# A change to a kernel

A Trainium2 kernel in raw Bass. Each change is traced through the code before it is run; then its result is given, and at the end why.

## The inputs

The reference program's inputs, by name, type and shape:

~~~text
x: float32 [128, 64, 128]
adj: int32 [128, 64, 64]
L0_gnn_W: float32 [128, 128]
L0_gnn_a: float32 [1, 256]
L0_ffn_Wq_pk: float32 [128, 1024]
L0_ffn_pk_keys: float32 [2, 128, 8, 64]
L0_ffn_Wq: float32 [128, 1024]
L0_ffn_keys_table: float32 [131072, 128]
L0_ffn_values_table: float32 [131072, 128]
L0_ffn_Wo: float32 [1024, 128]
L1_gnn_W_msg: float32 [128, 128]
L1_gnn_W_upd: float32 [128, 128]
L1_gnn_bias: float32 [128]
L1_ffn_attention_mask: float32 [8, 1, 1, 2048]
L1_ffn_wr: float32 [128, 1]
L1_ffn_br: float32 [1]
L1_ffn_w1: float32 [128, 512]
L1_ffn_b1: float32 [512]
L1_ffn_w2: float32 [512, 128]
L1_ffn_b2: float32 [128]
~~~

## The kernel

This version passes the check below. Parts that the changes do not touch are left out, as marked.

~~~python
from contextlib import ExitStack
import numpy as np
import concourse.bass as bass
from concourse import mybir
ALU = mybir.AluOpType
ACT = mybir.ActivationFunctionType
AX = mybir.AxisListType
F32 = mybir.dt.float32
U32 = mybir.dt.uint32
U8 = mybir.dt.uint8
I32 = mybir.dt.int32
P = 128
G = 64
D = 128
H = 8
TOPK = 16
NKEY = 128
DK = 64
HID = 512
HC = HID // P
KEPT = 31
SLOTS = 4
ROW_GROUPS = ((0, 5), (5, 11), (11, TOPK))
NG = len(ROW_GROUPS)
SIDE_HEAD = H - 1
SIDE = 5
SIDE_GROUPS = ((SIDE, 9), (9, 13), (13, TOPK))
ROW_BYTES = 2 * D * 4
SP_FETCHES = ([(j, q, q + 32) for j in (0, 1) for q in range(0, P, 32)]
              + [(4, 0, 32), (4, 32, 64), (4, 64, 96), (4, 96, 112)])
ACT_FETCHES = ([(j, q, q + 16) for j in (2, 3) for q in (0, 16)]
               + [(j, q, q + 12) for j in (2, 3) for q in range(32, P, 12)] + [(4, 112, P)])
SP_ROWS = sum(q1 - q0 for _, q0, q1 in SP_FETCHES)
ACT_ROWS = sum(q1 - q0 for _, q0, q1 in ACT_FETCHES)
assert SP_ROWS + ACT_ROWS == SIDE * P
TURNS = H * NG
HALF = HC // 2
QUAD = 4
EPS = 1e-5
NEG_EDGE = -1.0e9
NEG_CAUSAL = -1.0e30
NEG_TAKEN = -3.0e38
GELU_C = 1.5957691216057308
GELU_A = 0.044715
BLOCKS = ((0, 1, 0, 8), (1, 1, 0, 4), (2, 2, 0, 2), (4, 4, 0, 1),
          (0, 1, 8, 8), (1, 1, 4, 4), (2, 2, 2, 3), (4, 4, 1, 2), (8, 8, 0, 1))
CAND = sum(ni * nj for _, ni, _, nj in BLOCKS)
NEAR = sum(ni * nj for _, ni, _, nj in BLOCKS[:4])
PLACE = 2.0 ** 15
class Tile:
    def __init__(self, i, p):
        self.i, self.p, self.n = i, p, i * 2 + p
    def next(self):
        return Tile(self.i, 1) if self.p == 0 else Tile(self.i + 1, 0)
    def prev(self):
        return Tile(self.i, 0) if self.p == 1 else Tile(self.i - 1, 1)
class Steps:
    def __init__(self, eng, sem):
        self.eng, self.sem, self.count = eng, sem, 0
    def mark(self, ins):
        self.count += 1
        ins.then_inc(self.sem, 1)
    def settle(self):
        self.eng.wait_ge(self.sem, self.count)
    def then(self, ins):
        self.mark(ins)
        self.settle()
    def restart(self):
        self.settle()
        self.eng.sem_clear(self.sem)
        self.count = 0
def pool_groups(h):
    return SIDE_GROUPS if h == SIDE_HEAD else ROW_GROUPS
def build(nc, x, adj, gat_wT, gat_a, wq_pk, keysT, wq, table, wo, w_msg, w_upd, bias, wr, br, w1, b1, w2, b2, out):
    TILES = x.shape[0] // P
    ctx = ExitStack()
    with ctx:
        def sb(name, shape, dt=F32):
            return ctx.enter_context(nc.sbuf_tensor(name, shape, dt))
        def bank(name):
            return ctx.enter_context(nc.psum_tensor(name, [P, 4, P], F32))
        def sem(name):
            return ctx.enter_context(nc.semaphore(name))
        def sems(name, n):
            return [sem(f"{name}{i}") for i in range(n)]
        ident = sb("ident", [P, P])
        ident_g = sb("ident_g", [P, G])
        before_g = sb("before_g", [P, G])
        before = sb("before", [P, P])
        causal = sb("causal", [P, P])
        neg_edge = sb("neg_edge", [P, G])
        place_i = sb("place_i", [P, CAND], I32)
        place = sb("place", [P, CAND])
        head_i = sb("head_i", [P, H], I32)
        head_row = sb("head_row", [P, H])
        gat_w_sb = sb("gat_w_sb", [P, D])
        a_cols = sb("a_cols", [P, 2])
        a_left = sb("a_left", [P, P])
        a_right = sb("a_right", [P, P])
        wq_pk_sb = sb("wq_pk_sb", [P, 2 * H * DK])
        keys_sb = sb("keys_sb", [P, H, 2, NKEY])
        wq_sb = sb("wq_sb", [P, H * D])
        wo_sb = sb("wo_sb", [P, H, D])
        w_msg_sb = sb("w_msg_sb", [P, D])
        w_upd_sb = sb("w_upd_sb", [P, D])
        bias_sb = sb("bias_sb", [P, D])
        wr_col = sb("wr_col", [P, 1])
        wr_sb = sb("wr_sb", [P, P])
        br_sb = sb("br_sb", [P, 1])
        w1_sb = sb("w1_sb", [P, HID])
        b1_sb = sb("b1_sb", [P, HC])
        w2_sb = sb("w2_sb", [P, HC, D])
        b2_sb = sb("b2_sb", [P, D])
        x_in = sb("x_in", [P, 2, D])
        adj_in = sb("adj_in", [P, 2, G], I32)
        adj_f = sb("adj_f", [P, 2, P])
        x1 = sb("x1", [P, 2, D])
        qT = sb("qT", [P, 2, H, P])
        row_idx = sb("row_idx", [P, 2, H, TOPK], U32)
        row_w = sb("row_w", [P, 2, H, TOPK])
        out_sb = sb("out_sb", [P, 2, D])
        ln_stats = sb("ln_stats", [P, 4, 6])
        ln_mv = sb("ln_mv", [P, 4, 2])
        ln_ve = sb("ln_ve", [P, 4])
        ln_log = sb("ln_log", [P, 4])
        ln_r0 = sb("ln_r0", [P, 4])
        ln_c = sb("ln_c", [P, 4])
        ln_r = sb("ln_r", [P, 4])
        xn = sb("xn", [P, 4, D])
        xnT = sb("xnT", [P, 4, P])
        gh_sb = sb("gh_sb", [P, D])
        ghT_sb = sb("ghT_sb", [P, P])
        no_edge = sb("no_edge", [P, G], I32)
        edge_raw = sb("edge_raw", [P, G])
        edge = sb("edge", [P, G])
        gat_negmax = sb("gat_negmax", [P, 1])
        gat_sum = sb("gat_sum", [P, 1])
        gat_rsum = sb("gat_rsum", [P, 1])
        gat_p = sb("gat_p", [P, P])
        gat_pT_sb = sb("gat_pT_sb", [P, P])
        qpT = sb("qpT", [P, H, P])
        best = sb("best", [P, 2 * QUAD, 2, TOPK])
        best_u = sb("best_u", [P, QUAD, 2, TOPK], U32)
        left = sb("left", [P, 4, NKEY])
        pair_left = sb("pair_left", [P, QUAD, CAND])
        top_s = sb("top_s", [P, QUAD, TOPK])
        top_u = sb("top_u", [P, QUAD, TOPK], U32)
        top_place = sb("top_place", [P, QUAD, TOPK])
        apart = sb("apart", [P, QUAD, TOPK // 2, CAND])
        row_f = sb("row_f", [P, QUAD, TOPK])
        top_d = sb("top_d", [P, QUAD, TOPK])
        top_e = sb("top_e", [P, QUAD, TOPK])
        top_sum = sb("top_sum", [P, QUAD])
        top_rsum = sb("top_rsum", [P, QUAD])
        rows = sb("rows", [P, SLOTS, TOPK, 2 * D])
        side = sb("side", [P, 2, SIDE, 2 * D])
        side_f = sb("side_f", [P, SIDE])
        side_at = sb("side_at", [SIDE, 2, P], U32)
        table_bytes = table.bitcast(U8).flatten()
        diag = sb("diag", [P, 2, TOPK, P])
        kT_sb = sb("kT_sb", [P, 2, P])
        kv_sb = sb("kv_sb", [P, 4, 2 * D])
        at_sm = sb("at_sm", [P, 2, P])
        at_negmax = sb("at_negmax", [P, 2])
        at_sum = sb("at_sum", [P, 2])
        at_rsum = sb("at_rsum", [P, 2])
        at_p = sb("at_p", [P, 2, P])
        at_pn = sb("at_pn", [P, 2, P])
        at_pT_sb = sb("at_pT_sb", [P, 2, P])
        at_oT_sb = sb("at_oT_sb", [P, H, P])
        x2 = sb("x2", [P, D])
        x3 = sb("x3", [P, D])
        mh_sb = sb("mh_sb", [P, D + 1])
        deg_c = sb("deg_c", [P, 3])
        upd_b = sb("upd_b", [P, D])
        node_sum = sb("node_sum", [P, D])
        wts = sb("wts", [P, G])
        wts_tmp = sb("wts_tmp", [P, G])
        own_w = sb("own_w", [P, 1])
        rank_gt = sb("rank_gt", [P, 1])
        rank_eq = sb("rank_eq", [P, 1])
        rank = sb("rank", [P, 1])
        scale_w = sb("scale_w", [P, 1])
        hid = sb("hid", [P, HC, P])
        hid_q = sb("hid_q", [P, HC, P])
        hid_a = sb("hid_a", [P, HC, P])
        hid_e = sb("hid_e", [P, HC, P])
        hid_g = sb("hid_g", [P, HC, P])
        y_sb = sb("y_sb", [P, D])
        ps_kv = [bank(f"ps_kv{i}") for i in range(2)]
        ps_sim = [bank(f"ps_sim{i}") for i in range(2)]
        ps_at = bank("ps_at")
        ps_c = bank("ps_c")
        ps_hid = bank("ps_hid")
        ps_pair = ctx.enter_context(nc.psum_tensor("ps_pair", [P, 2 * QUAD, G], F32))
        gat_consts_loaded = sem("gat_consts_loaded")
        consts_loaded = sem("consts_loaded")
        consts_made = sem("consts_made")
        consts_spread = sem("consts_spread")
        x_loaded = sems("x_loaded", 2)
        adj_loaded = sems("adj_loaded", 2)
        inputs_used = sem("inputs_used")
        stored = sems("stored", 2)
        var_ready = sems("var_ready", 4)
        rstd_ready = sems("rstd_ready", 4)
        xn_ready = sems("xn_ready", 4)
        xnT_psum = sems("xnT_psum", 4)
        xnT_ready = sems("xnT_ready", 4)
        gat_h = sem("gat_h")
        gat_h_sb = sem("gat_h_sb")
        gat_e = sem("gat_e")
        gat_e_sb = sem("gat_e_sb")
        gat_max = sem("gat_max")
        gat_exp = sem("gat_exp")
        gat_pT = sem("gat_pT")
        gat_pT_done = sem("gat_pT_done")
        gat_o = sem("gat_o")
        q_psum = sem("q_psum")
        q_copied = sem("q_copied")
        sim_ready = sem("sim_ready")
        sim_used = sem("sim_used")
        top_ready = sem("top_ready")
        top_exp = sem("top_exp")
        choice_ready = sem("choice_ready")
        rows_landed = [sems(f"rows_landed{h}_", NG) for h in range(H)]
        side_cols = sem("side_cols")
        side_psum = sem("side_psum")
        side_ready = sem("side_ready")
        sp_landed = sems("sp_landed", 2)
        act_landed = sems("act_landed", 2)
        side_done = sem("side_done")
        side_go = sem("side_go")
        pool_go = sem("pool_go")
        diag_ready = sem("diag_ready")
        kv_done = sem("kv_done")
        kv_copied = sem("kv_copied")
        at_kT = sem("at_kT")
        at_kT_done = sem("at_kT_done")
        at_s = sem("at_s")
        at_max = sem("at_max")
        at_exp = sem("at_exp")
        at_norm = sem("at_norm")
        at_pT = sem("at_pT")
        at_pT_done = sem("at_pT_done")
        at_oT = sem("at_oT")
        at_oT_done = sem("at_oT_done")
        mem_out = sem("mem_out")
        msg_h = sem("msg_h")
        msg_h_sb = sem("msg_h_sb")
        msg_sum = sem("msg_sum")
        ffn_in = sem("ffn_in")
        hid_ready = sem("hid_ready")
        hid_square = sem("hid_square")
        gelu_arg = sem("gelu_arg")
        gelu_exp = sem("gelu_exp")
        gelu_ready = sem("gelu_ready")
        ffn_out = sem("ffn_out")
        out_ready = sem("out_ready")
        vec_steps = sem("vec_steps")
        vec_go = sem("vec_go")
        act_steps = sem("act_steps")
        GAT_CONSTS = [(a_cols[:, :], gat_a), (gat_w_sb[:, :], gat_wT)]
        CONSTS = [
            (wq_pk_sb[:, :], wq_pk), (keys_sb[0:DK, :, 0, :], keysT[0:DK]), (keys_sb[DK:P, :, 1, :], keysT[DK:P]),
            (wq_sb[:, :], wq), (wo_sb[:, :, :], wo.rearrange("(h d) n -> d h n", d=D)),
            (w_msg_sb[:, :], w_msg), (w_upd_sb[:, :], w_upd), (bias_sb[:, :], bias.partition_broadcast(P)),
            (wr_col[:, :], wr), (br_sb[:, :], br.partition_broadcast(P)), (w1_sb[:, :], w1),
            (b1_sb[:, :], b1), (w2_sb[:, :, :], w2.rearrange("(c p) n -> p c n", p=P)),
            (b2_sb[:, :], b2.partition_broadcast(P)),
        ]
        MEMSETS = 10
        POOL_CONSTS = MEMSETS + 3
        SPREAD = 10
        T_NORM0, T_PROJECT, T_EDGES, T_SOFTMAX, T_MIX, T_NORM1, T_QUERIES = 1, 2, 3, 4, 5, 6, 7
        T_WO, T_NORM2, T_MESSAGES, T_SUMS, T_NORM3, T_HIDDEN, T_OUT = 4, 9, 10, 11, 12, 13, 15
        T_SIMS = (8, 9, 11, 13)
        T_MORE_QUERIES = (20, 21)
        T_KEYS = (8, 10, 12, 14)
        T_PAIRS = (12, 16)
        T_SIDE = 20
        T_FETCHES = tuple(range(21))
        def pair_at(prev, t, turn):
            k = turn // 6 - 1
            return (t, k, turn % 6) if k >= 0 else (prev, H // 2 - 1, turn % 6)
        block = ctx.enter_context(nc.Block())
        def addresses(kind, t, j, q0, q1):
            _, picks = nc.values_load_multi_w_load_instructions(
                side_at[j:j + 1, t.p, q0:q1], engines=(kind,), min_val=0, max_val=(H * NKEY * NKEY - 1) * ROW_BYTES,
                skip_runtime_bounds_check_because="it is made of two keys' numbers and a head's")
            return picks
        def fetch(queue, t, j, q, at):
            return queue.dma_start(side[q:q + 1, t.p, j, :].bitcast(U8), table_bytes[bass.ds(at, ROW_BYTES)].unsqueeze(0))
        @block.sync
        def _(sp):
            def load(t):
                sp.dma_start(x_in[:, t.p, :], x[bass.ds(t.n * P, P), :]).then_inc(x_loaded[t.p], 16)
                sp.dma_start(adj_in[:, t.p, :], adj[bass.ds(t.n * P, P), :]).then_inc(adj_loaded[t.p], 16)
            def side_rows(t):
                sp.wait_ge(side_ready, t.n + 1)
                sp.wait_ge(side_done, t.n + 1)
                sp.sem_inc(side_go, 1)
                for j, q0, q1 in SP_FETCHES:
                    picks = addresses(mybir.EngineType.SP, t, j, q0, q1)
                    for q in range(q0, q1):
                        fetch(sp, t, j, q, picks[q - q0]).then_inc(sp_landed[t.p], 16)
            def load_after(t):
                sp.wait_ge(inputs_used, t.n + 1)
                load(Tile(t.i + 1, t.p))
            def store(t):
                sp.wait_ge(out_ready, t.n + 1)
                sp.dma_start(out[bass.ds(t.n * P, P), :], out_sb[:, t.p, :]).then_inc(stored[t.p], 16)
            sp.sem_inc(stored[0], 16)
            sp.sem_inc(stored[1], 16)
            load(Tile(0, 0))
            for dst, src in GAT_CONSTS:
                sp.dma_start(dst, src).then_inc(gat_consts_loaded, 16)
            sp.wait_ge(consts_made, 1)
            for dst, src in CONSTS:
                sp.dma_start(dst, src).then_inc(consts_loaded, 16)
            load(Tile(0, 1))
            load_after(Tile(0, 0))
            side_rows(Tile(0, 0))
            load_after(Tile(0, 1))
            side_rows(Tile(0, 1))
            with sp.Fori(0, TILES // 2 - 2) as i:
                load_after(Tile(i + 1, 0))
                store(Tile(i, 0))
                side_rows(Tile(i + 1, 0))
                load_after(Tile(i + 1, 1))
                store(Tile(i, 1))
                side_rows(Tile(i + 1, 1))
            for p in range(2):
                store(Tile(TILES // 2 - 2, p))
                side_rows(Tile(TILES // 2 - 1, p))
            for p in range(2):
                store(Tile(TILES // 2 - 1, p))
            for p in range(2):
                sp.wait_ge(stored[p], 16 * (TILES // 2 + 1))
        @block.gpsimd
        def _(pool):
            pool.memset(keys_sb[:, :, :, :], 0.0).then_inc(consts_made, 1)
            pool.memset(ident[:, :], 0.0).then_inc(consts_made, 1)
            pool.memset(causal[:, :], 0.0).then_inc(consts_made, 1)
            pool.memset(before[:, :], 1.0).then_inc(consts_made, 1)
            pool.memset(neg_edge[:, :], NEG_EDGE).then_inc(consts_made, 1)
            pool.memset(adj_f[:, :, :], 0.0).then_inc(consts_made, 1)
            pool.memset(gat_p[:, :], 0.0).then_inc(consts_made, 1)
            pool.memset(mh_sb[:, D:D + 1], 1.0).then_inc(consts_made, 1)
            pool.iota(place_i[:, :], [[1, CAND]], base=0, channel_multiplier=0).then_inc(consts_made, 1)
            pool.iota(head_i[:, :], [[1, H]], base=0, channel_multiplier=0).then_inc(consts_made, 1)
            pool.wait_ge(consts_made, MEMSETS)
            pool.affine_select(out=ident[:, :], in_=ident[:, :], compare_op=ALU.not_equal, fill=1.0, base=0,
                               pattern=[[-1, P]], channel_multiplier=1).then_inc(consts_made, 1)
            pool.affine_select(out=before[:, :], in_=before[:, :], compare_op=ALU.is_gt, fill=0.0, base=0,
                               pattern=[[-1, P]], channel_multiplier=1).then_inc(consts_made, 1)
            pool.affine_select(out=causal[:, :], in_=causal[:, :], compare_op=ALU.is_ge, fill=NEG_CAUSAL, base=0,
                               pattern=[[-1, P]], channel_multiplier=1).then_inc(consts_made, 1)
            def gathers(t):
                for h in range(H):
                    slot = h % SLOTS
                    if h % QUAD == 0:
                        pool.wait_ge(choice_ready, t.n * 2 + h // QUAD + 1)
                    pool.wait_ge(kv_done, t.n * H + h + 1)
                    pool.sem_inc(pool_go, 1)
                    for group, (j0, j1) in enumerate(pool_groups(h)):
                        for j in range(j0, j1):
                            pool.indirect_dma_start(
                                out=rows[:, slot, j, :], out_offset=None, in_=table,
                                in_offset=bass.IndirectOffsetOnAxis(ap=row_idx[:, t.p, h, j:j + 1], axis=0),
                            ).then_inc(rows_landed[h][group], 16)
            with pool.Fori(0, TILES // 2) as i:
                gathers(Tile(i, 0))
                gathers(Tile(i, 1))
        @block.vector
        def _(dve):
            own = Steps(dve, vec_steps)
            mark, then, settle = own.mark, own.then, own.settle
            V = nc.vector
            def norm_stats(t, j, src):
                then(V.bn_stats(ln_stats[:, j, :], src))
                then(V.bn_aggr(ln_mv[:, j, :], ln_stats[:, j, :]))
                V.tensor_scalar(ln_ve[:, j:j + 1], ln_mv[:, j, 1:2], EPS, None, ALU.add).then_inc(var_ready[j], 1)
            def norm_apply(t, j, src):
                ve, r0, c, r = (b[:, j:j + 1] for b in (ln_ve, ln_r0, ln_c, ln_r))
                dve.wait_ge(rstd_ready[j], t.n + 1)
                then(V.scalar_tensor_tensor(c, r0, r0, ve, ALU.mult, ALU.mult))
                then(V.tensor_scalar(c, c, -0.5, 1.5, ALU.mult, ALU.add))
                then(V.tensor_tensor(r, r0, c, ALU.mult))
                V.tensor_scalar(xn[:, j, :], src, ln_mv[:, j, 0:1], r, ALU.subtract, ALU.mult).then_inc(xn_ready[j], 1)
            def scores_max(t, k):
                dve.wait_ge(at_s, t.n * 4 + k + 1)
                then(V.tensor_tensor(at_sm[:, :, :], ps_at[:, 2:4, :],
                                     causal[:, :].unsqueeze(1).to_broadcast([P, 2, P]), ALU.add))
                V.tensor_reduce(at_negmax[:, :], at_sm[:, :, :], AX.X, ALU.max, negate=True).then_inc(at_max, 1)
            def scores_norm(t, k):
                dve.wait_ge(at_exp, t.n * 4 + k + 1)
                then(V.reciprocal(at_rsum[:, :], at_sum[:, :]))
                V.tensor_tensor(at_pn[:, :, :], at_p[:, :, :],
                                at_rsum[:, :].unsqueeze(2).to_broadcast([P, 2, P]), ALU.mult).then_inc(at_norm, 1)
            def f_norm0(t):
                dve.wait_ge(x_loaded[t.p], (t.i + 1) * 16)
                norm_stats(t, 0, x_in[:, t.p, :])
                norm_apply(t, 0, x_in[:, t.p, :])
            def f_edges(t):
                dve.wait_ge(adj_loaded[t.p], (t.i + 1) * 16)
                mark(V.tensor_scalar(no_edge[:, :], adj_in[:, t.p, :], 0.0, None, ALU.is_equal))
                dve.wait_ge(gat_e_sb, t.n + 1)
                then(V.scalar_tensor_tensor(edge[:, :], edge_raw[:, :], 0.2, edge_raw[:, :], ALU.mult, ALU.max))
                then(V.copy_predicated(edge[:, :], no_edge[:, :], neg_edge[:, :]))
                V.tensor_reduce(gat_negmax[:, :], edge[:, :], AX.X, ALU.max, negate=True).then_inc(gat_max, 1)
            def f_sum(t):
                dve.wait_ge(gat_exp, t.n + 1)
                mark(V.reciprocal(gat_rsum[:, :], gat_sum[:, :]))
            def f_residual(t):
                dve.wait_ge(gat_o, t.n + 1)
                settle()
                then(V.scalar_tensor_tensor(x1[:, t.p, :], ps_c[:, 1, :], gat_rsum[:, :], x_in[:, t.p, :],
                                            ALU.mult, ALU.add))
                norm_stats(t, 1, x1[:, t.p, :])
                norm_apply(t, 1, x1[:, t.p, :])
            def f_adjacency(t):
                for g in range(2):
                    r = slice(g * G, (g + 1) * G)
                    mark(V.tensor_copy(adj_f[r, t.p, r], adj_in[r, t.p, :]))
                settle()
                dve.sem_inc(inputs_used, 1)
            def keys_first(t, q):
                dve.wait_ge(sim_ready, t.n * 4 + q + 1)
                dve.sem_inc(vec_go, 1)
                for c in range(4):
                    e, side = 2 * (q % 2) + c % 2, c // 2
                    mark(V.max(best[:, e, side, 0:8], ps_sim[q % 2][:, c, :]))
                settle()
                for c in range(4):
                    e, side = 2 * (q % 2) + c % 2, c // 2
                    mark(V.match_replace(left[:, c, :], best[:, e, side, 0:8], ps_sim[q % 2][:, c, :], NEG_TAKEN))
            def keys_rest(t, q):
                for c in range(4):
                    e, side = 2 * (q % 2) + c % 2, c // 2
                    ins = V.max_index(best_u[:, e, side, 0:8], best[:, e, side, 0:8], ps_sim[q % 2][:, c, :])
                    if c < 3:
                        mark(ins)
                    else:
                        ins.then_inc(sim_used, 1)
                settle()
                for c in range(4):
                    e, side = 2 * (q % 2) + c % 2, c // 2
                    mark(V.max(best[:, e, side, 8:16], left[:, c, :]))
                settle()
                for c in range(4):
                    e, side = 2 * (q % 2) + c % 2, c // 2
                    mark(V.max_index(best_u[:, e, side, 8:16], best[:, e, side, 8:16], left[:, c, :]))
            def pair_scores(t, d):
                settle()
                dve.wait_ge(sim_used, t.n * 4 + 2 * d + 2)
                mark(V.tensor_copy(best[:, QUAD:2 * QUAD, 0, :], best_u[:, :, 0, :]))
                then(V.tensor_scalar(best[:, QUAD:2 * QUAD, 1, :], best_u[:, :, 1, :], float(NKEY), None, ALU.mult))
                at = 0
                for i0, ni, j0, nj in BLOCKS:
                    a = best[:, :, 0, i0:i0 + ni].unsqueeze(3).to_broadcast([P, 2 * QUAD, ni, nj])
                    b = best[:, :, 1, j0:j0 + nj].unsqueeze(2).to_broadcast([P, 2 * QUAD, ni, nj])
                    o = ps_pair[:, :, at:at + ni * nj].rearrange("p e (i j) -> p e i j", i=ni)
                    mark(V.tensor_tensor(o, a, b, ALU.add))
                    at += ni * nj
                settle()
                mark(V.tensor_tensor(ps_pair[:, QUAD:2 * QUAD, 0:CAND], ps_pair[:, QUAD:2 * QUAD, 0:CAND],
                                     place[:, :].unsqueeze(1).to_broadcast([P, QUAD, CAND]), ALU.add))
            def pairs_first(t, d):
                for e in range(QUAD):
                    mark(V.max(top_s[:, e, 0:8], ps_pair[:, e, 0:CAND]))
                settle()
                for e in range(QUAD):
                    mark(V.match_replace(pair_left[:, e, :], top_s[:, e, 0:8], ps_pair[:, e, 0:CAND], NEG_TAKEN))
                for e in range(QUAD):
                    mark(V.max_index(top_u[:, e, 0:8], top_s[:, e, 0:8], ps_pair[:, e, 0:CAND]))
                settle()
            def pairs_rest(t, d):
                for e in range(QUAD):
                    mark(V.max(top_s[:, e, 8:16], pair_left[:, e, :]))
                settle()
                for e in range(QUAD):
                    mark(V.max_index(top_u[:, e, 8:16], top_s[:, e, 8:16], pair_left[:, e, :]))
                V.tensor_tensor(top_d[:, :, :], top_s[:, :, :], top_s[:, :, 0:1].to_broadcast([P, QUAD, TOPK]),
                                ALU.subtract).then_inc(top_ready, 1)
                settle()
                then(V.tensor_scalar(top_place[:, :, :], top_u[:, :, :], PLACE, None, ALU.mult))
            def pair_rows(t, d, half):
                ks = slice(half * 8, half * 8 + 8)
                n = (NEAR, CAND)[half]
                settle()
                then(V.tensor_tensor(
                    apart[:, :, :, 0:n], ps_pair[:, QUAD:2 * QUAD, 0:n].unsqueeze(2).to_broadcast([P, QUAD, 8, n]),
                    top_place[:, :, ks].unsqueeze(3).to_broadcast([P, QUAD, 8, n]), ALU.subtract))
                mark(V.tensor_reduce(row_f[:, :, ks], apart[:, :, :, 0:n], AX.X, ALU.min, apply_absolute_value=True))
            def pair_weights(t, d):
                hs = slice(QUAD * d, QUAD * (d + 1))
                settle()
                mark(V.tensor_tensor(row_idx[:, t.p, hs, :], row_f[:, :, :],
                                     head_row[:, hs].unsqueeze(2).to_broadcast([P, QUAD, TOPK]), ALU.add))
                if SIDE_HEAD // QUAD == d:
                    V.tensor_scalar(side_f[:, :], row_f[:, SIDE_HEAD % QUAD, 0:SIDE],
                                    float(SIDE_HEAD * NKEY * NKEY), None, ALU.add).then_inc(side_cols, 1)
                dve.wait_ge(top_exp, t.n * 2 + d + 1)
                then(V.tensor_reduce(top_sum[:, :], top_e[:, :, :], AX.X, ALU.add))
                then(V.reciprocal(top_rsum[:, :], top_sum[:, :]))
                V.tensor_tensor(row_w[:, t.p, hs, :], top_e[:, :, :],
                                top_rsum[:, :].unsqueeze(2).to_broadcast([P, QUAD, TOPK]),
                                ALU.mult).then_inc(choice_ready, 1)
            def side_addresses(t):
                dve.wait_ge(side_psum, t.n + 1)
                V.tensor_scalar(side_at[:, t.p, :], ps_hid[0:SIDE, 0, :], float(ROW_BYTES), None,
                                ALU.mult).then_inc(side_ready, 1)
            def t_residual(t):
                dve.wait_ge(mem_out, t.n + 1)
                then(V.tensor_tensor(x2[:, :], ps_hid[:, 0, :], x1[:, t.p, :], ALU.add))
                norm_stats(t, 2, x2[:, :])
                norm_apply(t, 2, x2[:, :])
            def t_sums(t):
                dve.wait_ge(msg_sum, t.n + 1)
                deg = ps_c[:, 0, 0:1]
                mark(V.tensor_scalar(deg_c[:, 0:1], deg, 1.0, None, ALU.max))
                mark(V.tensor_scalar(deg_c[:, 1:2], deg, 0.0, None, ALU.is_gt))
                mark(V.tensor_tensor(upd_b[:, :], ps_c[:, 2, :], bias_sb[:, :], ALU.add))
                settle()
                then(V.reciprocal(deg_c[:, 2:3], deg_c[:, 0:1]))
                then(V.tensor_tensor(deg_c[:, 0:1], deg_c[:, 1:2], deg_c[:, 2:3], ALU.mult))
                then(V.scalar_tensor_tensor(node_sum[:, :], ps_c[:, 3, :], deg_c[:, 0:1], upd_b[:, :],
                                            ALU.mult, ALU.add))
                then(V.scalar_tensor_tensor(x3[:, :], node_sum[:, :], 0.0, x2[:, :], ALU.max, ALU.add))
                norm_stats(t, 3, x3[:, :])
                norm_apply(t, 3, x3[:, :])
            def t_hidden(t):
                dve.wait_ge(ffn_in, t.n + 1)
                for half in range(2):
                    cs = slice(half * HALF, (half + 1) * HALF)
                    V.tensor_tensor(hid[:, cs, :], ps_hid[:, cs, :],
                                    b1_sb[:, cs].unsqueeze(2).to_broadcast([P, HALF, P]), ALU.add).then_inc(hid_ready, 1)
                for g in range(2):
                    r = slice(g * G, (g + 1) * G)
                    mark(V.tensor_scalar(wts[r, :], ps_c[r, 1, r], br_sb[r, :], None, ALU.add))
            def t_gelu_arg(t):
                for half in range(2):
                    cs = slice(half * HALF, (half + 1) * HALF)
                    dve.wait_ge(hid_square, t.n * 2 + half + 1)
                    then(V.tensor_tensor(hid_a[:, cs, :], hid_q[:, cs, :], hid[:, cs, :], ALU.mult))
                    V.tensor_scalar(hid_a[:, cs, :], hid_a[:, cs, :], -50.0, -GELU_C, ALU.max,
                                    ALU.mult).then_inc(gelu_arg, 1)
                then(V.scalar_tensor_tensor(wts_tmp[:, :], wts[:, :], 1.0, ident_g[:, :], ALU.mult, ALU.mult,
                                            accum_out=own_w[:, :]))
                then(V.tensor_scalar(wts_tmp[:, :], wts[:, :], own_w[:, :], None, ALU.is_gt, ALU.add,
                                     accum_out=rank_gt[:, :]))
                then(V.scalar_tensor_tensor(wts_tmp[:, :], wts[:, :], own_w[:, :], before_g[:, :], ALU.is_equal,
                                            ALU.mult, accum_out=rank_eq[:, :]))
                then(V.tensor_tensor(rank[:, :], rank_gt[:, :], rank_eq[:, :], ALU.add))
                mark(V.scalar_tensor_tensor(scale_w[:, :], rank[:, :], KEPT - 0.5, own_w[:, :], ALU.is_lt, ALU.mult))
            def t_gelu(t):
                for half in range(2):
                    cs = slice(half * HALF, (half + 1) * HALF)
                    dve.wait_ge(gelu_exp, t.n * 2 + half + 1)
                    then(V.reciprocal(hid_e[:, cs, :], hid_e[:, cs, :]))
                    V.tensor_tensor(hid_g[:, cs, :], hid[:, cs, :], hid_e[:, cs, :], ALU.mult).then_inc(gelu_ready, 1)
            def t_out(t):
                dve.wait_ge(ffn_out, t.n + 1)
                then(V.tensor_tensor(y_sb[:, :], ps_c[:, 2, :], b2_sb[:, :], ALU.add))
                then(V.scalar_tensor_tensor(y_sb[:, :], y_sb[:, :], scale_w[:, :], xn[:, 3, :], ALU.mult, ALU.add))
                dve.wait_ge(stored[t.p], (t.i + 1) * 16)
                V.tensor_tensor(out_sb[:, t.p, :], y_sb[:, :], x3[:, :], ALU.add).then_inc(out_ready, 1)
            def step(prev, t, nxt):
                for turn in range(TURNS):
                    of, k, part = pair_at(prev, t, turn)
                    if of and part == 1:
                        scores_max(of, k)
                        scores_norm(of, k)
                    if nxt:
                        if turn == T_NORM0 - 1: f_norm0(nxt)
                        if turn == T_EDGES: f_edges(nxt)
                        if turn == T_SOFTMAX: f_sum(nxt)
                        if turn == T_MIX: f_residual(nxt)
                    if prev:
                        if turn == T_WO: t_residual(prev)
                        if turn == T_SUMS: t_sums(prev)
                        if turn == T_HIDDEN: t_hidden(prev)
                        if turn == T_HIDDEN + 1:
                            t_gelu_arg(prev)
                            t_gelu(prev)
                        if turn == T_OUT: t_out(prev)
                    if nxt:
                        if turn == T_SUMS: f_adjacency(nxt)
                        for d in range(2):
                            if turn == T_PAIRS[d]: pair_scores(nxt, d)
                            if turn == T_PAIRS[d] + 1: pairs_first(nxt, d)
                            if turn == T_PAIRS[d] + 2:
                                pairs_rest(nxt, d)
                                pair_rows(nxt, d, 0)
                            if turn == T_PAIRS[d] + 3:
                                pair_rows(nxt, d, 1)
                                pair_weights(nxt, d)
                        if turn == T_SIDE: side_addresses(nxt)
                        for q in range(4):
                            if turn == T_KEYS[q]: keys_first(nxt, q)
                            if turn == T_KEYS[q] + 1: keys_rest(nxt, q)
                own.restart()
            def begin(t):
                f_norm0(t)
                f_edges(t)
                f_sum(t)
                f_residual(t)
                f_adjacency(t)
                dve.wait_ge(consts_loaded, 16 * len(CONSTS))
                V.tensor_copy(wr_sb[:, :], wr_col[:, 0:1].to_broadcast([P, P])).then_inc(consts_spread, 1)
                dve.wait_ge(consts_spread, SPREAD)
                for d in range(2):
# ... lines 613 to 623 left out
            def end(t):
                scores_max(t, H // 2 - 1)
                scores_norm(t, H // 2 - 1)
                t_residual(t)
                t_sums(t)
                t_hidden(t)
                t_gelu_arg(t)
                t_gelu(t)
                t_out(t)
            dve.wait_ge(consts_made, POOL_CONSTS)
            dve.wait_ge(gat_consts_loaded, 16 * len(GAT_CONSTS))
            V.tensor_copy(a_left[:, :], a_cols[:, 0:1].to_broadcast([P, P])).then_inc(consts_spread, 1)
            V.tensor_copy(a_right[:, :], a_cols[:, 1:2].to_broadcast([P, P])).then_inc(consts_spread, 1)
            V.tensor_scalar(place[:, :], place_i[:, :], PLACE, None, ALU.mult).then_inc(consts_spread, 1)
            V.tensor_scalar(head_row[:, :], head_i[:, :], float(NKEY * NKEY), None, ALU.mult).then_inc(consts_spread, 1)
            for g in range(2):
                r = slice(g * G, (g + 1) * G)
# ... lines 641 to 644 left out
            begin(first)
            step(None, first, first.next())
            with dve.Fori(0, TILES // 2 - 1) as i:
                step(Tile(i, 0), Tile(i, 1), Tile(i + 1, 0))
                step(Tile(i, 1), Tile(i + 1, 0), Tile(i + 1, 1))
            step(last.prev(), last, None)
            end(last)
        @block.scalar
        def _(act):
            own = Steps(act, act_steps)
            A = nc.scalar
            def rstd(t, j):
                act.wait_ge(var_ready[j], t.n + 1)
                own.then(A.activation(ln_log[:, j:j + 1], ln_ve[:, j:j + 1], ACT.Ln))
                A.activation(ln_r0[:, j:j + 1], ln_log[:, j:j + 1], ACT.Exp, scale=-0.5).then_inc(rstd_ready[j], 1)
            def copy_xnT(t, j):
                act.wait_ge(xnT_psum[j], t.n + 1)
                A.copy(xnT[:, j, :], ps_c[:, 0, :]).then_inc(xnT_ready[j], 1)
            def diagonals(t, h, group, between=None):
                j0, j1 = ROW_GROUPS[group]
                q = q1 = 0
                if between:
# ... lines 667 to 673 left out
                if group == 0 and h % QUAD == 0:
                    act.wait_ge(choice_ready, t.n * 2 + h // QUAD + 1)
                for j in range(j0, j1):
                    ins = A.activation(diag[:, h % 2, j, :], ident[:, :], ACT.Copy, scale=row_w[:, t.p, h, j:j + 1])
                    if j1 == TOPK and j == j1 - 1:
                        ins.then_inc(diag_ready, 1)
                    upto = q1 if j == j1 - 1 else min(q1, q + 2)
                    for q in range(q, upto):
                        fetch(act, tf, jf, q, picks[q - q0]).then_inc(act_landed[tf.p], 16)
                    q = upto
            def copy_kv(t, h):
                act.wait_ge(kv_done, t.n * H + h + 1 + SLOTS)
                A.copy(kv_sb[:, h % 4, :], ps_kv[h % 2][:, 0:2, :].rearrange("p a b -> p (a b)")).then_inc(kv_copied, 1)
            def copy_kT(t, k):
                act.wait_ge(at_kT, t.n * 4 + k + 1)
                A.copy(kT_sb[:, :, :], ps_at[:, 0:2, :]).then_inc(at_kT_done, 1)
            def scores_exp(t, k):
                act.wait_ge(at_max, t.n * 4 + k + 1)
                for b in range(2):
                    ins = A.activation(at_p[:, b, :], at_sm[:, b, :], ACT.Exp, bias=at_negmax[:, b:b + 1],
                                       accum_out=at_sum[:, b:b + 1])
                ins.then_inc(at_exp, 1)
            def copy_pT(t, k):
                act.wait_ge(at_pT, t.n * 4 + k + 1)
                A.copy(at_pT_sb[:, :, :], ps_at[:, 0:2, :]).then_inc(at_pT_done, 1)
            def copy_oT(t, k):
                act.wait_ge(at_oT, t.n * 4 + k + 1)
                A.copy(at_oT_sb[:, 2 * k:2 * k + 2, :], ps_at[:, 2:4, :]).then_inc(at_oT_done, 1)
            def f_copies(t):
                act.wait_ge(gat_h, t.n + 1)
                own.mark(A.copy(ghT_sb[:, :], ps_c[:, 2, :]))
                A.copy(gh_sb[:, :], ps_c[:, 1, :]).then_inc(gat_h_sb, 1)
            def f_edges(t):
                act.wait_ge(gat_e, t.n + 1)
                for g in range(2):
                    r = slice(g * G, (g + 1) * G)
                    ins = A.copy(edge_raw[r, :], ps_c[r, 3, r])
                ins.then_inc(gat_e_sb, 1)
                act.wait_ge(gat_max, t.n + 1)
                for g in range(2):
                    r = slice(g * G, (g + 1) * G)
                    ins = A.activation(gat_p[r, r], edge[r, :], ACT.Exp, bias=gat_negmax[r, :],
                                       accum_out=gat_sum[r, :])
                ins.then_inc(gat_exp, 1)
            def f_softmax(t):
                act.wait_ge(gat_pT, t.n + 1)
                A.copy(gat_pT_sb[:, :], ps_c[:, 0, :]).then_inc(gat_pT_done, 1)
            def f_queries(t, part, u):
                act.wait_ge(q_psum, t.n * 4 + part + 1)
                if part < 2:
                    dst, s = qpT[:, 4 * part:4 * part + 4, :], 1.0
                else:
                    dst, s = qT[:, t.p, 4 * (part - 2):4 * (part - 2) + 4, :], float(D) ** -0.5
                A.mul(dst, ps_sim[part % 2][:, :, :], s).then_inc(q_copied, 1)
            def top_exps(t, d):
                act.wait_ge(top_ready, t.n * 2 + d + 1)
                A.activation(top_e[:, :, :], top_d[:, :, :], ACT.Exp).then_inc(top_exp, 1)
            def t_messages(t):
                act.wait_ge(msg_h, t.n + 1)
                A.copy(mh_sb[:, 0:D], ps_c[:, 1, :]).then_inc(msg_h_sb, 1)
            def t_square(t, half):
                act.wait_ge(hid_ready, t.n * 2 + half + 1)
                cs = slice(half * HALF, (half + 1) * HALF)
                own.then(A.activation(hid_q[:, cs, :], hid[:, cs, :], ACT.Square))
                A.activation(hid_q[:, cs, :], hid_q[:, cs, :], ACT.Copy, bias=1.0, scale=GELU_A).then_inc(hid_square, 1)
            def t_exp(t, half):
                act.wait_ge(gelu_arg, t.n * 2 + half + 1)
                cs = slice(half * HALF, (half + 1) * HALF)
                own.then(A.activation(hid_e[:, cs, :], hid_a[:, cs, :], ACT.Exp))
                A.activation(hid_e[:, cs, :], hid_e[:, cs, :], ACT.Copy, bias=1.0).then_inc(gelu_exp, 1)
            def step(prev, t, nxt):
                for turn in range(TURNS):
                    h, group = divmod(turn, NG)
                    if h + 1 < H:
                        diagonals(t, h + 1, group, (t, T_FETCHES.index(turn)) if turn in T_FETCHES else None)
                    elif nxt:
                        diagonals(nxt, 0, group)
# ... lines 751 to 822 left out
            begin(first)
            step(None, first, first.next())
            with act.Fori(0, TILES // 2 - 1) as i:
                step(Tile(i, 0), Tile(i, 1), Tile(i + 1, 0))
                step(Tile(i, 1), Tile(i + 1, 0), Tile(i + 1, 1))
            step(last.prev(), last, None)
            end(last)
        @block.tensor
        def _(pe):
            T = nc.tensor
            def mm(out, lhsT, rhs, start=True, stop=True):
                return T.matmul(out, lhsT, rhs, start=start, stop=stop)
            def turn_xn(t, j):
                pe.wait_ge(xn_ready[j], t.n + 1)
                T.transpose(ps_c[:, 0, :], xn[:, j, :], ident[:, :]).then_inc(xnT_psum[j], 1)
            def weigh(t, h, group):
                slot, b = h % SLOTS, h % 2
                j0, j1 = pool_groups(h)[group]
                first, last = pool_groups(h)[0][0], TOPK - 1
                if group == 0:
                    pe.wait_ge(diag_ready, t.n * H + h + 1)
                    pe.wait_ge(kv_copied, t.n * H + h + 1)
                pe.wait_ge(rows_landed[h][group], (t.n + 1) * (16 * (j1 - j0)))
                acc = ps_kv[b][:, 0:2, :].rearrange("p a b -> p (a b)")
                if j1 == TOPK and h == SIDE_HEAD:
                    pe.wait_ge(sp_landed[t.p], (t.i + 1) * (16 * SP_ROWS))
                    pe.wait_ge(act_landed[t.p], (t.i + 1) * (16 * ACT_ROWS))
                    for j in range(SIDE):
                        ins = mm(acc, diag[:, b, j, :], side[:, t.p, j, :], start=False, stop=False)
                    ins.then_inc(side_done, 1)
                for j in range(j0, j1):
                    ins = mm(acc, diag[:, b, j, :], rows[:, slot, j, :], start=j == first, stop=j == last)
                if j1 == TOPK:
                    ins.then_inc(kv_done, 1)
            def turn_k(t, k, first=False):
                pe.wait_ge(kv_copied, t.n * H + 2 * k + 2 + 2)
                if not first:
                    pe.wait_ge(at_oT_done, t.n * 4 + k)
                for b in range(2):
                    ins = T.transpose(ps_at[:, b, :], kv_sb[:, (2 * k + b) % 4, 0:D], ident[:, :])
                ins.then_inc(at_kT, 1)
            def scores(t, k):
                pe.wait_ge(q_copied, t.n * 4 + 4)
                pe.wait_ge(at_kT_done, t.n * 4 + k + 1)
                for b in range(2):
                    ins = mm(ps_at[:, 2 + b, :], qT[:, t.p, 2 * k + b, :], kT_sb[:, b, :])
                ins.then_inc(at_s, 1)
            def turn_p(t, k):
                pe.wait_ge(at_norm, t.n * 4 + k + 1)
                for b in range(2):
                    ins = T.transpose(ps_at[:, b, :], at_pn[:, b, :], ident[:, :])
                ins.then_inc(at_pT, 1)
            def attend(t, k):
                pe.wait_ge(at_pT_done, t.n * 4 + k + 1)
                for b in range(2):
                    ins = mm(ps_at[:, 2 + b, :], kv_sb[:, (2 * k + b) % 4, D:2 * D], at_pT_sb[:, b, :])
                ins.then_inc(at_oT, 1)
            def f_project(t):
                pe.wait_ge(xnT_ready[0], t.n + 1)
                mm(ps_c[:, 1, :], xnT[:, 0, :], gat_w_sb[:, :])
                mm(ps_c[:, 2, :], gat_w_sb[:, :], xnT[:, 0, :]).then_inc(gat_h, 1)
            def f_edges(t):
                pe.wait_ge(gat_h_sb, t.n + 1)
                mm(ps_c[:, 3, :], ghT_sb[:, :], a_left[:, :], stop=False)
                mm(ps_c[:, 3, :], a_right[:, :], ghT_sb[:, :], start=False).then_inc(gat_e, 1)
            def f_softmax(t):
                pe.wait_ge(gat_exp, t.n + 1)
                T.transpose(ps_c[:, 0, :], gat_p[:, :], ident[:, :]).then_inc(gat_pT, 1)
            def f_mix(t):
                pe.wait_ge(gat_pT_done, t.n + 1)
                mm(ps_c[:, 1, :], gat_pT_sb[:, :], gh_sb[:, :]).then_inc(gat_o, 1)
            def f_queries(t, part, first=False):
                if part < 2:
                    pe.wait_ge(xnT_ready[1], t.n + 1)
                    if not first:
                        pe.wait_ge(q_copied, t.n * 4 - 1 + part)
                else:
                    pe.wait_ge(sim_used, t.n * 4 + part + 1)
                w = wq_pk_sb if part < 2 else wq_sb
                for c in range(4):
                    n = 4 * (part % 2) + c
                    ins = mm(ps_sim[part % 2][:, c, :], w[:, n * P:(n + 1) * P], xnT[:, 1, :])
                ins.then_inc(q_psum, 1)
            def similarities(t, q):
                if q < 2:
                    pe.wait_ge(q_copied, t.n * 4 + 2)
                else:
                    pe.wait_ge(sim_used, t.n * 4 + q - 1)
                for side in range(2):
                    chunk = 4 * side + q
                    ins = mm(ps_sim[q % 2][:, 2 * side:2 * side + 2, :].rearrange("p a b -> p (a b)"),
                             qpT[:, chunk, :], keys_sb[:, chunk, :, :].rearrange("p a b -> p (a b)"))
                ins.then_inc(sim_ready, 1)
            def turn_side(t):
                pe.wait_ge(side_cols, t.n + 1)
                T.transpose(ps_hid[0:SIDE, 0, :], side_f[:, :], ident[:, :]).then_inc(side_psum, 1)
            def t_wo(t, behind):
                pe.wait_ge(at_oT_done, t.n * 4 + 4)
                pe.wait_ge(side_ready, t.n + 1 + behind)
                for h in range(H):
                    ins = mm(ps_hid[:, 0, :], at_oT_sb[:, h, :], wo_sb[:, h, :], start=h == 0, stop=h == H - 1)
                ins.then_inc(mem_out, 1)
            def t_messages(t):
                pe.wait_ge(xnT_ready[2], t.n + 1)
                mm(ps_c[:, 2, :], xnT[:, 2, :], w_upd_sb[:, :])
                mm(ps_c[:, 1, :], xnT[:, 2, :], w_msg_sb[:, :]).then_inc(msg_h, 1)
            def t_sums(t):
                pe.wait_ge(msg_h_sb, t.n + 1)
                mm(ps_c[:, 3, :], adj_f[:, t.p, :], mh_sb[:, 0:D])
                mm(ps_c[:, 0, 0:1], adj_f[:, t.p, :], mh_sb[:, D:D + 1]).then_inc(msg_sum, 1)
            def t_hidden(t):
                pe.wait_ge(xnT_ready[3], t.n + 1)
                mm(ps_c[:, 1, :], wr_sb[:, :], xnT[:, 3, :])
                for c in range(HC):
                    ins = mm(ps_hid[:, c, :], w1_sb[:, c * P:(c + 1) * P], xnT[:, 3, :])
                ins.then_inc(ffn_in, 1)
            def t_out(t):
                for c in range(HC):
                    if c % HALF == 0:
                        pe.wait_ge(gelu_ready, t.n * 2 + c // HALF + 1)
                    ins = mm(ps_c[:, 2, :], hid_g[:, c, :], w2_sb[:, c, :], start=c == 0, stop=c == HC - 1)
                ins.then_inc(ffn_out, 1)
            def step(prev, t, nxt):
                for turn in range(TURNS):
# ... lines 947 to 949 left out
                    if of:
                        if part == 0: turn_k(of, k, first=prev is None and k == 0)
                        if part == 1: scores(of, k)
                        if part == 2: turn_p(of, k)
# ... lines 954 to 994 left out
            def end(t):
                turn_k(t, H // 2 - 1)
                scores(t, H // 2 - 1)
                turn_p(t, H // 2 - 1)
                attend(t, H // 2 - 1)
                t_wo(t, 0)
                turn_xn(t, 2)
                t_messages(t)
                t_sums(t)
                turn_xn(t, 3)
                t_hidden(t)
                t_out(t)
# ... lines 1007 to 1013 left out
            begin(first)
            step(None, first, first.next())
            with pe.Fori(0, TILES // 2 - 1) as i:
                step(Tile(i, 0), Tile(i, 1), Tile(i + 1, 0))
                step(Tile(i, 1), Tile(i + 1, 0), Tile(i + 1, 1))
            step(last.prev(), last, None)
            end(last)
def layout(x, adj, L0_gnn_W, L0_gnn_a, L0_ffn_Wq_pk, L0_ffn_pk_keys, L0_ffn_Wq, L0_ffn_keys_table,
# ... lines 1022 to 1024 left out
    keys = np.asarray(L0_ffn_pk_keys)
    keys = keys.transpose(2, 3, 0, 1).reshape(4, 2, DK, 2, NKEY)
    keys = keys.transpose(1, 2, 3, 0, 4).reshape(P, H, NKEY)
    return {
        "x": c(np.asarray(x).reshape(-1, D)), "adj": c(np.asarray(adj).reshape(-1, G)),
# ... lines 1030 to 1036 left out
def kernel(**inputs):
# ... lines 1038 to 1044 left out
    args = [nc.dram_tensor(k, a.shape, mybir.dt.from_np(a.dtype), kind="ExternalInput").ap()
            for k, a in arrays.items()]
    out = nc.dram_tensor("out_dram", (shape[0] * shape[1], shape[2]), F32, kind="ExternalOutput").ap()
# ... lines 1048 to 1051 left out
~~~

## The check

Each version is built for the chip and then run in the instruction-level simulator with its race detector on. The run must end, and the outputs must be finite and agree with the reference within bounds. A version can fail by a data race, a semaphore race, a deadlock, NaN or inf, wrong values, a read of memory that it has not written, or a refusal by the build. The simulator fills memory that was never written with NaN and refuses most reads of bytes that still belong to an earlier tile.

## Change 1, to the kernel above

~~~diff
--- before.py
+++ after.py
@@ -192,6 +192,7 @@
         ps_at = bank("ps_at")
         ps_c = bank("ps_c")
         ps_hid = bank("ps_hid")
+        second = ps_kv[0][:, 2, :].rearrange("p (e k) -> p e k", k=TOPK)
         ps_pair = ctx.enter_context(nc.psum_tensor("ps_pair", [P, 2 * QUAD, G], F32))
         gat_consts_loaded = sem("gat_consts_loaded")
         consts_loaded = sem("consts_loaded")
@@ -454,11 +455,12 @@
                 settle()
                 dve.wait_ge(sim_used, t.n * 4 + 2 * d + 2)
                 mark(V.tensor_copy(best[:, QUAD:2 * QUAD, 0, :], best_u[:, :, 0, :]))
-                then(V.tensor_scalar(best[:, QUAD:2 * QUAD, 1, :], best_u[:, :, 1, :], float(NKEY), None, ALU.mult))
+                mark(V.tensor_copy(second[:, 0:QUAD, :], best[:, 0:QUAD, 1, :]))
+                then(V.tensor_scalar(second[:, QUAD:2 * QUAD, :], best_u[:, :, 1, :], float(NKEY), None, ALU.mult))
                 at = 0
                 for i0, ni, j0, nj in BLOCKS:
                     a = best[:, :, 0, i0:i0 + ni].unsqueeze(3).to_broadcast([P, 2 * QUAD, ni, nj])
-                    b = best[:, :, 1, j0:j0 + nj].unsqueeze(2).to_broadcast([P, 2 * QUAD, ni, nj])
+                    b = second[:, :, j0:j0 + nj].unsqueeze(2).to_broadcast([P, 2 * QUAD, ni, nj])
                     o = ps_pair[:, :, at:at + ni * nj].rearrange("p e (i j) -> p e i j", i=ni)
                     mark(V.tensor_tensor(o, a, b, ALU.add))
                     at += ni * nj
~~~

### Trace

1. The hunks in order. Hunk 1 adds the name `second`, a view `ps_kv[0][:, 2, :]` rearranged to [P, 8, 16] fp32. It covers columns 256 to 383 of the bank of `ps_kv[0]` and takes no new allocation. Hunk 2a adds `V.tensor_copy(second[:, 0:QUAD, :], best[:, 0:QUAD, 1, :])`. Hunk 2b moves the scaled key numbers from `best[:, QUAD:, 1, :]` to `second[:, QUAD:2 * QUAD, :]`. Hunk 2c makes operand `b` of all nine block adds read `second`. No semaphore changes, apart from one more `mark` on `vec_steps`.

2. Shapes and space. 8 × 16 = 128 elements, exactly one quarter of [P, 4, P]. The block `(0, 1, 8, 8)` reads `second[:, :, 8:16]`, inside 16. The banks are two `ps_kv`, two `ps_sim`, `ps_at`, `ps_c`, `ps_hid`, and `ps_pair` (8 × 64 × 4 = 2048 bytes): eight, unchanged.

3. Operand legality. Are there two PSUM inputs in one VectorE instruction? In the block add, `a` is `best` in SBUF, `b` is in PSUM and `o` is in PSUM. That is one PSUM input. The later add of `place` reads `ps_pair` and an SBUF tensor. Both new writes are fp32, a 4-byte dtype. These forms are legal.

4. Who writes `second` before it is read? Halves 0:4 and 4:8 are written by the two instructions just ahead of the loop. `mark` counts the first, `then` counts the second and waits for both, so the adds see both. The old bytes `best[:, QUAD:, 1, :]` now go unwritten, but the only readers of the upper entries are `a`, which takes side 0, and the moved `b`. No stale name remains.

5. Reuse on VectorE itself. For d = 1, the new writes follow d = 0's block adds; the `settle()` before the `place` add already waited for those. Nothing is open on this engine.

6. Does the matmul group destroy the data? `acc = ps_kv[b][:, 0:2, :]` writes columns 0 to 255. `start=True` clears written-bits over the bank but not data, and VectorE does not rely on the bits. Byte overlap is absent, so the stored values themselves survive.

7. Bank sharing is another matter. The Trainium skill's PSUM page says two engines in one bank and quadrant at once collide, disjoint columns included, with no arbitration by the hardware. TensorE writes this bank in `weigh` for even h, and ScalarE reads it in `copy_kv`. The question is whether any semaphore keeps `pair_scores` away from them.

8. Run a middle step. `T_PAIRS = (12, 16)` and NG = 3. With 24 turns of eight heads in three groups, turn 12 corresponds to h = 4, group 0, b = 0. The exact call sites of `weigh` and `copy_kv` are in left-out lines. For head 4 the body of `weigh` shows its waits: `diag_ready`, `kv_copied`, `rows_landed`. In the printed code the increments of these come from ScalarE and DMA, none from `pair_scores`.

9. The other direction: before its writes, `pair_scores(nxt, 0)` waits on `settle()` and on `sim_used` at t.n * 4 + 2, both VectorE's own increments. Earlier turns waited on `sim_ready`, `msg_sum` and `at_s` for k = 0. None reports that head 4's group is finished or not yet started; no `kv_done` or `kv_copied` wait appears in VectorE's printed code.

10. Could an indirect chain order them? At turn 13 `scores_max` and `scores_norm` of k = 1 lead through `at_norm` to `turn_p`, which TensorE runs at part 2, turn 14. That can hold back TensorE's instructions after `turn_p`, but not head 4's earlier groups, whose work is nominally in turns 12 and 13. The k = 1 `turn_k` and `scores` wait for ScalarE copies only. So those matmuls and the nine block adds are unordered.

11. The second pass, d = 1 at turn 16, falls nominally in head 5's bank 1; ScalarE's read of head 4 from bank 0 has only `kv_done` as its own wait and VectorE still waits for neither, but VectorE's earlier wait on `top_exp` in `pair_weights(nxt, 0)` likely covers that read. The prologue of `begin` is partly left out, so it is not relied on.

12. Weighing. Legality, initialization and arithmetic hold. The missing order between VectorE's accesses to `second` and TensorE's `weigh` on the `ps_kv[0]` bank stands in every step with a next tile. A detector should report this PSUM bank conflict before any comparison of values. The forecast is a data race.

Verdict before the run: it fails with a data race (chance of passing: 5 in 100).

### Result

The version failed with a data race.

~~~text
PsumBankConflict: PSUM bank conflict (core 0): DVE WRITE(ps_kv0) and the earlier Activation READ(ps_kv0) both use PSUM bank 0, partitions 0-31, and nothing orders them: the earlier instruction is Activation instruction #229 and engine DVE is only synchronized with Activation instructions through #228.
Prior Instruction I-9883 : ACT TensorCopy wait:S[kv_done]>=7 out=[dt.float32@kv_sb_set+512:[[1024, 128], [1, 256]]] in=[dt.float32@ps_kv0_set:[[512, 128], [1, 256]]]  update:S[kv_copied]++1
Current Instruction I-8119 : DVE TensorCopy out=[dt.float32@ps_kv0_set+256:[[512, 128], [1, 64]]] in=[dt.float32@best_set+16:[[256, 128], [32, 4], [1, 16]]]  update:S[vec_steps]++1
~~~

## Trying a fix

The message shows this: DVE I-8119 writes `ps_kv0` unordered after Activation #229's read, with DVE synchronized only through #228. `second` needs an ordered bank. `ps_hid` orders `d = 1` already; `d = 0` needs one signal before TensorE's `t_hidden`.

~~~diff
--- before.py
+++ after.py
@@ -193,5 +193,5 @@
         ps_c = bank("ps_c")
         ps_hid = bank("ps_hid")
-        second = ps_kv[0][:, 2, :].rearrange("p (e k) -> p e k", k=TOPK)
+        second = ps_hid[:, 1, :].rearrange("p (e k) -> p e k", k=TOPK)
         ps_pair = ctx.enter_context(nc.psum_tensor("ps_pair", [P, 2 * QUAD, G], F32))
         gat_consts_loaded = sem("gat_consts_loaded")
@@ -251,4 +251,5 @@
         msg_sum = sem("msg_sum")
         ffn_in = sem("ffn_in")
+        hid_go = sem("hid_go")
         hid_ready = sem("hid_ready")
         hid_square = sem("hid_square")
@@ -599,4 +600,6 @@
                                 pair_weights(nxt, d)
                         if turn == T_SIDE: side_addresses(nxt)
+                    if prev and turn == T_PAIRS[0]: dve.sem_inc(hid_go, 1)
+                    if nxt:
                         for q in range(4):
                             if turn == T_KEYS[q]: keys_first(nxt, q)
@@ -629,4 +632,5 @@
                 t_residual(t)
                 t_sums(t)
+                dve.sem_inc(hid_go, 1)
                 t_hidden(t)
                 t_gelu_arg(t)
@@ -935,4 +939,5 @@
             def t_hidden(t):
                 pe.wait_ge(xnT_ready[3], t.n + 1)
+                pe.wait_ge(hid_go, t.n + 1)
                 mm(ps_c[:, 1, :], wr_sb[:, :], xnT[:, 3, :])
                 for c in range(HC):
~~~

At `d = 0`, `mem_out` orders the earlier matmuls and `hid_go` holds the later ones until the adds have settled. At `d = 1`, `ffn_in` comes before and `side_cols` after. `hid_go` rises once per previous tile and once in `end`, matching `t.n + 1`. Between `xn_ready[3]` and the signal VectorE waits for nothing new from TensorE, so a deadlock is unlikely. The left-out lines, which may use `ps_hid`, are the remaining risk. Chance of passing: 87 in 100.

The patched version passed the check.

The run bears out the cure: `second` stays in PSUM, ordered by `hid_go` in printed code, though turns in left-out lines were assumed; no chip run was made. The patch gives up overlap between TensorE's `t_hidden` and `pair_scores` at `d = 0`, and also holds the `ps_c` matmul ahead of it. "`mem_out` orders the earlier matmuls" is false for `step(None, first, first.next())`, which has no previous tile; there the `side_psum` wait of `side_addresses`, presumably called in the left-out lines of `begin`, covers `turn_side`'s transpose. "`ffn_in` comes before" is false for that step too, since `t_hidden` does not run in it; no printed call in that step makes TensorE use `ps_hid` between the two passes, and its next use is the transpose that waits for `side_cols`.

## Why change 1 failed

The Trainium skill's PSUM page gives the rule: engines are kept apart by bank and quadrant, not by bytes. Overlap raises `PSUM_COLLISION` and colliding reads mostly return wrong data, so ScalarE's copy could be wrong on a chip if the accesses overlap in time (not run on one). Before the change these operands lay in `best`, in SBUF, and no printed VectorE line touched `ps_kv`.

The trace in hindsight. The forecast was right. Steps 7 and 9 decided it: the shared bank, and no `kv_done` or `kv_copied` wait ahead of `pair_scores`. The message names the ScalarE read in `copy_kv`, whereas step 12 put TensorE's `weigh` first; step 11 had named a `copy_kv` read, but head 4's and for `d = 1`. The wait `kv_done`>=7 (0 * 8 + 2 + 1 + 4) and the offset 512 in `kv_sb` make the reported read head 2's in the first tile, not one of the middle step that step 8 ran. Step 9's list of earlier waits is short, since in a middle step `rstd_ready`, `mem_out` and others are also waited on before turn 12; its finding about the two missing waits stands. Steps 8, 10 and 11 placed `weigh` and the copies in turns whose calls are left out. The failing run settles that the order is missing for one ScalarE copy; it does not settle the TensorE pair or step 12's "every step with a next tile". The patched version leaves the `ps_kv[0]` bank altogether, so its pass does not settle them either.

To carry over. When scratch data moves into unused columns of a PSUM bank, check that every engine using any part of that bank in the same quadrants is ordered against the new accesses; disjoint columns are not enough.
